# A change to a kernel

A Trainium2 kernel in raw Bass. Each change is traced through the code before it is run; then its result is given, and at the end why.

## The inputs

From the reference program:

~~~python
kernel_name = 'mk_seq_postln_d2_jaxref_r8_54e96c'
~~~

The reference program's inputs, by name, type and shape:

~~~text
L0_attn_x: float32 [2, 512, 512]
L0_attn_Wq_down: float32 [512, 64]
L0_attn_Wq_up: float32 [64, 512]
L0_attn_Wq_rope: float32 [512, 8192]
L0_attn_Wkv_down: float32 [512, 64]
L0_attn_Wk_up: float32 [64, 512]
L0_attn_Wv_up: float32 [64, 512]
L0_attn_Wk_rope: float32 [512, 64]
L0_attn_Wo: float32 [512, 512]
L0_ffn_w1: float32 [1376, 512]
L0_ffn_w3: float32 [1376, 512]
L0_ffn_w2: float32 [512, 1376]
L0_ffn_lora_A1: float32 [16, 512]
L0_ffn_lora_B1: float32 [1376, 16]
L0_ffn_lora_A3: float32 [16, 512]
L0_ffn_lora_B3: float32 [1376, 16]
L0_ffn_lora_A2: float32 [16, 1376]
L0_ffn_lora_B2: float32 [512, 16]
L1_attn_Wq: float32 [512, 4096]
L1_attn_Wk: float32 [512, 1024]
L1_attn_Wv: float32 [512, 1024]
L1_attn_Wo: float32 [4096, 512]
L1_ffn_weight: float32 [512, 512]
L1_ffn_bias: float32 [512]
L1_ffn_centroids: float32 [64, 512]
L1_ffn_assignments: int32 [512]
~~~

## The kernel

This version passes the check below. Parts that the changes do not touch are left out, as marked.

~~~python
from contextlib import ExitStack
import concourse.bass as bass
from concourse import mybir
F32 = mybir.dt.float32
F32R = mybir.dt.float32r
ACT = mybir.ActivationFunctionType
ALU = mybir.AluOpType
AXX = mybir.AxisListType.X
P = 128
T = 1024
NB = 2
S = T // NB
D = 512
DC = D // P
# ... lines 15 to 25 left out
def latent_stage(nc, ctx, dram, sb):
    own = ExitStack()
    with own:
        def buf(name, shape, dt=F32):
            return own.enter_context(nc.sbuf_tensor(name, shape, dt))
# ... lines 31 to 35 left out
        hi = {"q": sb["X"][:, :, :].bitcast(F32R).rearrange("p t n -> p (t n)").rearrange("p (m t) -> p m t", m=DC),
# ... lines 37 to 41 left out
        bank = [own.enter_context(nc.psum_tensor(f"latent_ps{i}", [P, S], F32)) for i in range(8)]
        def sem(name):
            return ctx.enter_context(nc.semaphore(name))
# ... lines 45 to 54 left out
        jobs = [("c", 0, b) for b in range(NB)] + [("r", 0, b) for b in range(NB)]
        jobs += [(k, m, b) for k in "qk" for m in range(DC) for b in range(NB)]
# ... lines 57 to 59 left out
        def _(sp):
# ... lines 61 to 65 left out
            for i, k in enumerate("qk"):
                planes = (hi[k], hi[k], lo[k]) if k == "q" else (hi[k], lo[k], hi[k])
                for m in range(DC):
                    n = 4 + (i * DC + m) * NB + NB
# ... lines 70 to 90 left out
        def _(act):
            for n, (kind, m, b) in enumerate(jobs):
                act.wait_ge(ps_full, n + 1)
                src = bank[n % 8][:, :]
                if kind == "c":
                    out = cT[:, b * S:(b + 1) * S]
                elif kind == "r":
                    out = sb["K1"][:, b, :]
                elif kind == "v":
                    out = sb["V"][:, m, :]
                else:
                    out = hi[kind][:, m, b * S:(b + 1) * S]
                act.activation(out, src, ACT.Copy).then_inc(act_done, 1)
                if kind == "r":
                    for j in range(GH):
                        act.activation(sb["KX"][0:ROPE, b, j, :], bank[n % 8][0:ROPE, :], ACT.Copy).then_inc(rope_set, 1)
            act.wait_ge(act_done, len(jobs))
            act.wait_ge(rope_set, NB * GH)
        @block.vector
        def _(dve):
            dve.wait_ge(rows_set, 2)
            for b in range(NB):
# ... lines 113 to 115 left out
            dve.wait_ge(zeros_set, 2 * NB)
            for b in range(NB):
# ... lines 118 to 120 left out
            for c in range(DC):
                dve.tensor_copy(sb["xh"][:, c, :], xT[:, c, :]).then_inc(x_split, 1)
                dve.wait_ge(x_split, 2 * c + 1)
                dve.tensor_tensor(sb["xl"][:, c, :], xT[:, c, :], sb["xh"][:, c, :], ALU.subtract).then_inc(x_split, 1)
            dve.wait_ge(x_split, 2 * DC)
            for n, (kind, m, b) in enumerate(jobs):
# ... lines 127 to 129 left out
                src = bank[n % 8]
                if kind == "c":
                    continue
                if kind == "r":
                    dve.wait_ge(rope_set, GH * (b + 1))
                    for j in range(GH):
                        ins = dve.tensor_tensor(sb["K2"][0:ROPE, b, j, :], src[0:ROPE, :], sb["K1"][0:ROPE, b, :],
                                                ALU.subtract)
                    ins.then_inc(dve_done, 3 if b == 0 else 1)
                else:
                    dve.tensor_tensor(lo[kind][:, m, b * S:(b + 1) * S], src[:, :], hi[kind][:, m, b * S:(b + 1) * S],
                                      ALU.subtract).then_inc(dve_done, 1)
            dve.wait_ge(dve_done, 4 + 4 * DC)
            dve.wait_ge(zeros_set, (2 + GH) * NB)
        @block.tensor
        def _(pe):
            pe.wait_ge(w_in, 64)
            pe.wait_ge(x_in, 16)
            for n, (kind, m, b) in enumerate(jobs):
# ... lines 149 to 152 left out
                out = bank[n % 8][:, :]
# ... lines 154 to 157 left out
                else:
# ... lines 159 to 163 left out
                    elif kind == "k":
# ... lines 165 to 170 left out
def mla_stage(nc, ctx, dram, sb, groups=NG):
    SCALE = float((HD0 + ROPE) ** -0.5)
    own = ExitStack()
    with own:
        def buf(name, shape, dt=F32):
            return own.enter_context(nc.sbuf_tensor(name, shape, dt))
        def sem(name):
            return ctx.enter_context(nc.semaphore(name))
# ... lines 179 to 203 left out
        content_in = [sem(f"content_in{b}") for b in range(NB)]
# ... lines 205 to 209 left out
        scored = sem("scored")
# ... lines 211 to 217 left out
        gate_sp, gate_pool = sem("gate_sp"), sem("gate_pool")
# ... lines 219 to 232 left out
        def _(sp):
# ... lines 234 to 247 left out
            def body(g, first, last):
                for b in range(NB):
# ... lines 250 to 252 left out
                    if b == 0 and not last:
                        sp.wait_ge(w_split, 2 * g + 2)
                        sp.sem_inc(gate_sp, 1)
# ... lines 256 to 258 left out
                    if not last:
                        sp.wait_ge(scored, 8 * (n + 1))
                        sp.sem_inc(gate_sp, 1)
# ... lines 262 to 264 left out
        def _(pool):
            def split_w(g, pair, first):
                if pair == 0:
                    pool.wait_ge(w_in, 16 * (g + 1))
                if not first:
                    pool.wait_ge(q_made, 4 * g - 1 + pair)
                    pool.sem_inc(gate_pool, 1)
                pool.tensor_copy(w_hi[:, :, pair, :], w_raw[:, :, pair, :]).then_inc(w_step, 1)
                pool.wait_ge(w_step, 2 * g + pair + 1)
                pool.tensor_tensor(w_lo[:, :, pair, :], w_raw[:, :, pair, :], w_hi[:, :, pair, :],
                                   ALU.subtract).then_inc(w_split, 1)
            def values(g, b, n, first):
                if not first:
                    pool.wait_ge(pv_made, n - 1)
                    pool.sem_inc(gate_pool, 1)
# ... lines 280 to 284 left out
            def body(g, first, last):
                values(g, 0, 2 * g, first)
                if not last:
                    split_w(g + 1, 0, False)
                values(g, 1, 2 * g + 1, first)
# ... lines 290 to 293 left out
        def _(act):
            def high(n, b, pair):
                act.wait_ge(q_made, 2 * n + pair + 1)
                for k in range(2):
                    ins = act.activation(Q2[0:ROPE, b, 2 * pair + k, :], ps_x[k * ROPE:(k + 1) * ROPE, :], ACT.Copy)
                ins.then_inc(q_high, 1)
            def exp(n, j, half):
                act.wait_ge(scored, 8 * n + 2 * j + half + 1)
                act.activation(probs[:, j, 2 * half:2 * half + 2, :], ps_score[half][:, :, :], ACT.Exp,
                               scale=SCALE).then_inc(exped, 1)
            def take_o(n):
                act.wait_ge(pv_made, n + 1)
                act.activation(oT[:, :], ps_o[:, :], ACT.Copy).then_inc(o_taken, 1)
            for pair in range(2):
                high(0, 0, pair)
            def body(g, first, last):
                for b in range(NB):
# ... lines 311 to 315 left out
                    if not (first and b == 0):
                        act.wait_ge(row_in, 16 * n)
                    act.activation(mrow[0:GH, :], ps_max[0][0:GH, :], ACT.Copy, scale=-1.0).then_inc(row_made, 1)
                    if not (first and b == 0):
# ... lines 320 to 328 left out
        def _(dve):
            def low(n, b, pair):
                dve.wait_ge(q_high, 2 * n + pair + 1)
                for k in range(2):
                    ins = dve.tensor_tensor(Q1[ROPE:P, b, 2 * pair + k, :], ps_x[k * ROPE:(k + 1) * ROPE, :],
                                            Q2[0:ROPE, b, 2 * pair + k, :], ALU.subtract)
# ... lines 335 to 339 left out
            def normalise(g, b, n):
# ... lines 341 to 344 left out
                for t in range(ST):
                    ins = dve.tensor_tensor(O[:, b * ST + t, bass.ds(g * GH * HD0, GH * HD0)].rearrange(
                        "p (h d) -> p h d", h=GH), outs[:, t, :, 0:HD0],
                        recip[:, t, :, :].broadcast_to([P, GH, HD0]), ALU.mult)
# ... lines 349 to 354 left out
            def body(g, first, last):
                for b in range(NB):
# ... lines 357 to 360 left out
                    for kind, j, t in ORDER:
# ... lines 362 to 365 left out
                        if kind == "o" and not (first and b == 0):
# ... lines 367 to 371 left out
        def _(pe):
# ... lines 373 to 392 left out
            def scores(n, b, j, half, wait_free=True):
# ... lines 394 to 405 left out
                last.then_inc(scored, 1)
# ... lines 407 to 427 left out
            def body(g, first, last):
                for b in range(NB):
                    n = 2 * g + b
                    more = not (last and b == 1)
                    before = not (first and b == 0)
# ... lines 433 to 442 left out
                    for kind, j, k in ORDER:
# ... lines 444 to 451 left out
                        if kind == "q" and more:
                            if j == 0 and before:
                                pe.wait_ge(o_made, n)
                            elif j == 0:
# ... lines 456 to 468 left out
GQ = 4
# ... lines 470 to 472 left out
def merge_heads_stage(nc, ctx, dram, sb):
    own = ExitStack()
    with own:
        def sem(name):
            return ctx.enter_context(nc.semaphore(name))
# ... lines 478 to 513 left out
        def _(act):
            for t in range(TT):
# ... lines 516 to 518 left out
                act.activation(oT[:, t % 2, :, :], turned[t % 2][:, :, :], ACT.Copy).then_inc(o_taken, 1)
        @block.vector
        def _(dve):
            dve.wait_ge(loaded, 32)
            for t in range(TT):
                dve.wait_ge(y_made, t + 1)
                dve.tensor_tensor(X[:, t, :], made[t % 2][:, :], x[:, t, :], ALU.add).then_inc(y_taken, 1)
            dve.wait_ge(y_taken, TT)
def norm_stage(nc, ctx, name, sb, out=None):
    own = ExitStack()
    with own:
        def sem(s):
            return ctx.enter_context(nc.semaphore(name + s))
# ... lines 532 to 549 left out
        def _(dve):
# ... lines 551 to 559 left out
            for t in range(TT):
                dve.tensor_scalar(X[:, t, :], X[:, t, :], moments[:, t, 0:1], dev[:, t:t + 1],
                                  ALU.subtract, ALU.mult).then_inc(normed, 1)
            if out is None:
                for t in range(TT):
                    dve.wait_ge(high, t + 1)
                    dve.tensor_tensor(sb["xl"][:, :, t * P:(t + 1) * P], turned[t % 4][:, :, :],
                                      sb["xh"][:, :, t * P:(t + 1) * P], ALU.subtract).then_inc(low, 1)
                dve.wait_ge(low, TT)
        @block.scalar
        def _(act):
# ... lines 571 to 573 left out
            if out is None:
                for t in range(TT):
                    act.wait_ge(x_turned, t + 1)
                    act.activation(sb["xh"][:, :, t * P:(t + 1) * P], turned[t % 4][:, :, :], ACT.Copy)\
# ... lines 578 to 596 left out
def swiglu_stage(nc, ctx, dram, sb):
    own = ExitStack()
    with own:
        def buf(name, shape, dt=F32):
            return own.enter_context(nc.sbuf_tensor(name, shape, dt))
        def sem(name):
            return ctx.enter_context(nc.semaphore("ffn_" + name))
# ... lines 604 to 626 left out
        taken = sem("taken")
# ... lines 628 to 645 left out
        def _(act):
            for s, (i, c) in enumerate(steps):
                act.wait_ge(folded, NC * (s + 1))
                act.activation(w_hi[:, i, c, :], raw[:, s % 2, :], ACT.Copy).then_inc(w_high, 1)
            with act.Fori(0, NB) as half:
# ... lines 651 to 658 left out
        def _(dve):
            dve.sem_inc(g_made, ONE)
            dve.sem_inc(taken, ONE)
            for s, (i, c) in enumerate(steps):
                dve.wait_ge(raw_in[s % 2], 16 * (s // 2 + 1))
                for k, (at, n) in enumerate(CUTS):
                    j = NC * s + k
                    dve.wait_ge(delta, j + 1)
                    dve.scalar_tensor_tensor(out=raw[:, s % 2, at:at + n], in0=banks[j % 8][:, 0:n], scalar=LORA_SCALE,
                                             in1=raw[:, s % 2, at:at + n], op0=ALU.mult, op1=ALU.add)\
                       .then_inc(folded, 1)
                dve.wait_ge(w_high, s + 1)
                dve.tensor_tensor(w_lo[:, i, c, :], raw[:, s % 2, :], w_hi[:, i, c, :], ALU.subtract).then_inc(w_low, 1)
            dve.wait_ge(w2_in, 16)
            for m in range(HT):
                j = NC * len(steps) + m
                dve.wait_ge(delta, j + 1)
                dve.scalar_tensor_tensor(out=w2[:, m, :], in0=banks[j % 8][:, :], scalar=LORA_SCALE,
                                         in1=w2[:, m, :], op0=ALU.mult, op1=ALU.add).then_inc(folded, 1)
            with dve.Fori(0, NB) as half:
                for m in range(HT):
                    dve.wait_ge(gated, half * HT + m + 1)
                    if m >= 2:
                        dve.wait_ge(down, ONE + half * HT + m - 1)
                    else:
                        dve.wait_ge(down, ONE + half * HT)
                    dve.tensor_tensor(g[:, m % 2, :], banks[6 + m % 2][:, :], gate[:, m % 2, :], ALU.mult)\
                       .then_inc(g_made, 1)
                dve.wait_ge(down, ONE + (half + 1) * HT)
                for t in range(ST):
                    row = X[:, bass.ds(half * ST + t, 1), :].rearrange("p a n -> p (a n)")
                    dve.tensor_tensor(row, banks[t][:, :], row, ALU.add).then_inc(taken, 1)
            dve.wait_ge(taken, ONE + TT)
        @block.tensor
        def _(pe):
            pe.sem_inc(down, ONE)
            pe.wait_ge(lora_in, 64)
            j = 0
            for i, c in steps:
                for at, n in CUTS:
                    if j >= 8:
                        pe.wait_ge(folded, j - 7)
                    pe.matmul(banks[j % 8][:, 0:n], lora_a[:, i, c * P:(c + 1) * P], lora_b[:, i, at:at + n],
                              start=True, stop=True).then_inc(delta, 1)
                    j += 1
            for m in range(HT):
                pe.wait_ge(folded, j - 7)
                pe.matmul(banks[j % 8][:, :], a2[:, m * P:(m + 1) * P], b2[:, :], start=True, stop=True)\
                  .then_inc(delta, 1)
                j += 1
            pe.wait_ge(w_low, len(steps))
            pe.wait_ge(folded, j)
            def project(half, m):
                if m >= 2:
                    pe.wait_ge(g_made, ONE + half * HT + m - 1)
                else:
                    pe.wait_ge(g_made, ONE + half * HT)
                for i in range(2):
                    k = 0
                    for w, x in ((w_hi, xh), (w_lo, xh), (w_hi, xl)):
                        for c in range(DC):
                            last = pe.matmul(banks[4 + 2 * i + m % 2][:, :], w[:, i, c, m * P:(m + 1) * P],
                                             x[:, c, bass.ds(half * S, S)], start=k == 0, stop=k == 3 * DC - 1)
                            k += 1
                last.then_inc(hidden, 1)
            with pe.Fori(0, NB) as half:
                project(half, 0)
                pe.wait_ge(taken, ONE + half * ST)
                for m in range(HT):
                    if m + 1 < HT:
                        project(half, m + 1)
                    pe.wait_ge(g_made, ONE + half * HT + m + 1)
                    for t in range(ST):
                        last = pe.matmul(banks[t][:, :], g[:, m % 2, t * P:(t + 1) * P], w2[:, m, :],
                                         start=m == 0, stop=m == HT - 1)
                    last.then_inc(down, 1)
def gqa_stage(nc, ctx, dram, sb):
    own = ExitStack()
    with own:
        def buf(name, shape, dt=F32):
            return own.enter_context(nc.sbuf_tensor(name, shape, dt))
        def psum(name, shape):
            return own.enter_context(nc.psum_tensor(name, shape, F32))
        def sem(name):
            return ctx.enter_context(nc.semaphore("gqa_" + name))
        X, xh, xl, ident = sb["X"], sb["xh"], sb["xl"], sb["ident"]
        NU = GQ * NB
        wq_raw = buf("wq_raw", [P, GQ, DC, P])
        wkv_raw = buf("wkv_raw", [P, 2, DC, P])
        wo_raw = buf("wo_raw", [P, GQ, D])
        wq = [buf(f"wq_{k}", [P, GQ, DC, P], F32R) for k in ("hi", "lo")]
        wkv = [buf(f"wkv_{k}", [P, 2, DC, P], F32R) for k in ("hi", "lo")]
        wo = [buf(f"wo_{k}", [P, GQ, D], F32R) for k in ("hi", "lo")]
        K = [buf(f"k_{k}", [P, NB, S], F32R) for k in ("hi", "lo")]
# ... lines 753 to 761 stand in the diff
        minus_max = buf("minus_max", [P, ST])
        sums = buf("sums", [P, 2, ST])
        inverse = buf("inverse", [P, ST])
        mask = buf("mask_sb", [P, 2, P], F32R)
        mask_raw = buf("mask_raw", [P, 2, P])
        ps_s = [psum(f"ps_s{i}", [P, S]) for i in range(3)]
        place = {3: (0, 0), 2: (1, 0), 0: (1, 3 * P), 1: (2, 0)}
        ps_t = [psum(f"ps_t{i}", [P, S]) for i in range(2)]
        ps_r = [psum(f"ps_r{i}", [P, S]) for i in range(2)]
        ps_o = psum("ps_o1", [P, S])
        pieces = [[(0, 0)], [(1, 0), (3, 3 * P)], [(2, 0)]]
        tables_in = sem("tables_in")
        mask_set = sem("mask_set")
        wqkv_in = sem("wqkv_in")
        wo_in = sem("wo_in")
        step = sem("step")
        wkv_split = sem("wkv_split")
        wq_split = sem("wq_split")
        wo_split = sem("wo_split")
        made = sem("made")
        taken = sem("taken")
        v_taken = sem("v_taken")
        summed = sem("summed")
        r_high = sem("r_high")
        r_low = sem("r_low")
        scored = sem("scored")
        maxed = sem("maxed")
        exped = sem("exped")
        inverted = sem("inverted")
        normed = sem("normed")
        turned = sem("turned")
        t_taken = sem("t_taken")
        pv_made = sem("pv_made")
        o_high = sem("o_high")
        o_low = sem("o_low")
        gate_sp, gate_pool = sem("gate_sp"), sem("gate_pool")
        START, PER, TAKEN = 4, 3 * NU - 4, 3 * NU - 6
        def ring_query(u): return u
        def ring_next(k): return NU + k
        def ring_out(last, j): return (NU if last else NU + 4) + j
        def take_query(u): return u - 2
        def take_next(k): return NU - 2 + k
        def take_out(last, j): return (NU - 2 if last else NU + 2) + j
        ONE = 1
        RP = NU + 2
        block = own.enter_context(nc.Block())
        def run(engine, body):
            with engine.Fori(0, NKV - 1) as kv:
                body(kv, False)
            body(NKV - 1, True)
        @block.sync
        def _(sp):
            def load_qkv(kv):
                sp.dma_start(wkv_raw[:, :, :, :], dram["wkv1"][bass.ds(kv, 1), :, :, :, :].rearrange(
                    "a p i c n -> (a p) i c n")).then_inc(wqkv_in, 16)
                sp.dma_start(wq_raw[:, :, :, :], dram["wq1"][bass.ds(kv, 1), :, :, :, :].rearrange(
                    "a p h c n -> (a p) h c n")).then_inc(wqkv_in, 16)
            def load_wo(kv):
                sp.dma_start(wo_raw[:, :, :], dram["wo1"][bass.ds(kv, 1), :, :, :].rearrange(
                    "a p h n -> (a p) h n")).then_inc(wo_in, 16)
            load_qkv(0)
            sp.dma_start(tables[:, :, :], dram["tables"].rearrange("i p s -> p i s")).then_inc(tables_in, 16)
            load_wo(0)
            def body(kv, last):
                if not last:
                    sp.wait_ge(wkv_split, 2 * (kv + 1))
                    sp.sem_inc(gate_sp, 1)
                    sp.wait_ge(wq_split, GQ * (kv + 1))
                    sp.sem_inc(gate_sp, 1)
                    load_qkv(kv + 1)
                    sp.wait_ge(wo_split, GQ * (kv + 1))
                    sp.sem_inc(gate_sp, 1)
                    load_wo(kv + 1)
            run(sp, body)
        @block.gpsimd
        def _(pool):
            pool.memset(mask_raw[:, :, :], 0.0).then_inc(mask_set, 1)
            pool.wait_ge(mask_set, 1)
            pool.affine_select(out=mask_raw[:, 0, :], in_=mask_raw[:, 0, :], compare_op=ALU.not_equal, fill=1.0,
                               base=0, pattern=[[-1, P]], channel_multiplier=1).then_inc(mask_set, 1)
            pool.affine_select(out=mask_raw[:, 1, :], in_=mask_raw[:, 1, :], compare_op=ALU.is_ge, fill=-1e30,
                               base=0, pattern=[[-1, P]], channel_multiplier=1).then_inc(mask_set, 1)
            pool.wait_ge(mask_set, 3)
            pool.tensor_copy(mask[:, :, :], mask_raw[:, :, :]).then_inc(mask_set, 1)
            def split(parts, raw, count, at_step):
                pool.sem_inc(gate_pool, 1)
                hi, lo = parts
                pool.tensor_copy(hi, raw).then_inc(step, 1)
                pool.wait_ge(step, at_step)
                pool.tensor_tensor(lo, raw, hi, ALU.subtract).then_inc(count, 1)
            EACH = 2 + 2 * GQ
            def split_kv(i, at_step):
                split([w[:, i, :, :] for w in wkv], wkv_raw[:, i, :, :], wkv_split, at_step)
            def split_q(h, at_step):
# ... lines 856 to 889 stand in the diff
                        pool.wait_ge(made, START + PER * kv)
                    if u == 3 and not last:
                        pool.wait_ge(wqkv_in, 32 * (kv + 2))
                    for kind, h in after[u]:
                        if last and kind != "o":
                            continue
                        n += 1
# ... lines 897 to 911 stand in the diff
                   .then_inc(v_taken, 1)
            def softmax(i, u):
                for k, t in enumerate((3, 2, 0, 1)):
                    act.wait_ge(maxed, ST * i + (3 if k == 1 else k + 1))
                    bank, at = place[t]
                    n = (t + 1) * P
                    act.activation(probs[:, u % 2, t, 0:n], ps_s[bank][:, at:at + n], ACT.Exp,
                                   bias=minus_max[:, t:t + 1], accum_out=sums[:, u % 2, t:t + 1]).then_inc(exped, 1)
            def take_turned(kv, u, k):
                act.wait_ge(turned, 3 * (NU * kv + u) + k + 1)
                n = S if k < 2 else 2 * P
                act.activation(probsT[:, k, 0:n], ps_t[(u + k) % 2][:, 0:n], ACT.Copy).then_inc(t_taken, 1)
            def take_outputs(kv, u):
                i = NU * kv + u
# ... lines 926 to 969 stand in the diff
                        dve.wait_ge(scored, i + 1)
                    bank, at = place[t]
                    dve.tensor_reduce(minus_max[:, t:t + 1], ps_s[bank][:, at:at + (t + 1) * P], axis=AXX, op=ALU.max,
                                      negate=True).then_inc(maxed, 1)
            def normalise(i, u):
                dve.wait_ge(exped, ONE + ST * (i + 1))
                dve.reciprocal(inverse[:, :], sums[:, u % 2, :]).then_inc(inverted, 1)
                dve.wait_ge(inverted, i + 1)
                for t in range(ST):
                    n = (t + 1) * P
                    ins = dve.tensor_scalar(probs[:, u % 2, t, 0:n], probs[:, u % 2, t, 0:n], inverse[:, t:t + 1],
                                            None, ALU.mult)
                ins.then_inc(normed, 1)
            def low_o(i, u):
                dve.wait_ge(o_high, i + 1)
                dve.tensor_tensor(O[1][:, u % 2, u // 2, :], ps_o[:, :], O[0][:, u % 2, u // 2, :], ALU.subtract)\
                   .then_inc(o_low, 1)
# ... lines 987 to 996 stand in the diff
                    dve.wait_ge(made, ring + at + 1)
# ... lines 998 to 1014 stand in the diff
                low_o(i + NU - 1, NU - 1)
                for j in range(2, TT):
                    add_out(j)
            run(dve, body)
            dve.wait_ge(taken, TAKEN * NKV)
        @block.tensor
        def _(pe):
            TERMS = ((0, 0), (1, 0), (0, 1))
            x = (xh, xl)
            def project(w, sl, b, bank):
                k = 0
                for i, j in TERMS:
                    for c in range(DC):
                        last = pe.matmul(ps_r[bank][:, :], w[i][:, sl, c, :], x[j][:, c, b * S:(b + 1) * S],
                                         start=k == 0, stop=k == 3 * DC - 1)
                        k += 1
                last.then_inc(made, 1)
            def values(b, bank):
                for t in range(ST):
                    k = 0
                    at = b * S + t * P
                    for i, j in TERMS:
                        for c in range(DC):
                            last = pe.matmul(ps_r[bank][:, t * P:(t + 1) * P], x[j][:, c, at:at + P], wkv[i][:, 1, c, :],
                                             start=k == 0, stop=k == 3 * DC - 1)
                            k += 1
                last.then_inc(made, 1)
            def scores(i, u, rope):
                b = u % 2
                pe.wait_ge(r_low, rope + 1)
                pe.wait_ge(exped, ONE + ST * i)
                for t in (3, 2, 0, 1):
                    bank, at = place[t]
                    n = (t + 1) * P
                    out = ps_s[bank][:, at:at + n]
                    for k, (q, kk) in enumerate(TERMS):
                        pe.matmul(out, Q[q][:, b, t * P:(t + 1) * P], K[kk][:, b, 0:n], start=k == 0, stop=False)
                    last = pe.matmul(ps_s[bank][:, at + n - P:at + n], mask[:, 0, :], mask[:, 1, :],
                                     start=False, stop=True)
                last.then_inc(scored, 1)
            def turn(i, u, k):
                if k == 0:
                    pe.wait_ge(normed, i + 1)
                if k == 2:
                    pe.wait_ge(t_taken, 3 * i + 1)
                for tile, at in pieces[k]:
                    for t in range(tile, ST):
                        last = pe.transpose(ps_t[(u + k) % 2][:, at + (t - tile) * P:at + (t - tile + 1) * P],
                                            probs[:, u % 2, t, tile * P:(tile + 1) * P], ident[:, :])
                last.then_inc(turned, 1)
            def outputs(i, u):
                b = u % 2
                pe.wait_ge(o_low, ONE + i)
                for k, piece in enumerate(pieces):
                    pe.wait_ge(t_taken, 3 * i + k + 1)
                    for tile, at in piece:
                        last = pe.matmul(ps_o[:, tile * P:S], V[:, b, tile, :], probsT[:, k, at:at + S - tile * P],
                                         start=tile == 0, stop=k == 2)
                last.then_inc(pv_made, 1)
            def merge(last, tk, j):
                at = ring_out(last, j)
                pe.wait_ge(taken, tk + take_out(last, j) - 1)
                k = 0
                for o, w in TERMS:
                    for h in range(GQ):
                        ins = pe.matmul(ps_r[(START + at) % 2][:, :],
                                        O[o][:, j // ST, h, (j % ST) * P:(j % ST + 1) * P], wo[w][:, h, :],
                                        start=k == 0, stop=k == 3 * GQ - 1)
                        k += 1
                ins.then_inc(made, 1)
            pe.wait_ge(mask_set, 4)
            pe.wait_ge(wkv_split, 1)
            project(wkv, 0, 0, 0)
            pe.wait_ge(wq_split, 1)
            project(wq, 0, 0, 1)
            pe.wait_ge(taken, 1)
            project(wkv, 0, 1, 0)
            pe.wait_ge(taken, 2)
            project(wq, 0, 1, 1)
            def body(kv, last):
                tk = START + TAKEN * kv
                r = START + RP * kv
                i = NU * kv
                def query(u):
# ... lines 1099 to 1101 left out
                    else:
                        pe.wait_ge(taken, tk + take_query(u) - 1)
                    project(wq, u // 2, u % 2, (START + ring_query(u)) % 2)
                scores(i, 0, r - 3)
                pe.wait_ge(wkv_split, 2 * kv + 2)
                for b in range(NB):
                    pe.wait_ge(taken, tk + b - 1)
                    values(b, (START + b) % 2)
                query(2)
                for u in range(1, NU):
# ... lines 1112 to 1114 left out
                    if u < NU - 2:
                        query(u + 2)
                    elif not last:
                        b = u % 2
                        pe.wait_ge(wkv_split, 2 * kv + 3)
                        pe.wait_ge(taken, tk + take_next(2 * b) - 1)
                        project(wkv, 0, b, (START + ring_next(2 * b)) % 2)
                        pe.wait_ge(wq_split, GQ * (kv + 1) + 1)
                        pe.wait_ge(taken, tk + take_next(2 * b + 1) - 1)
                        project(wq, 0, b, (START + ring_next(2 * b + 1)) % 2)
# ... lines 1125 to 1128 left out
                for k in range(3):
                    turn(i + NU - 1, NU - 1, k)
                pe.wait_ge(wo_split, GQ * (kv + 1))
                pe.wait_ge(o_low, ONE + i + NU - 1)
                merge(last, tk, 0)
                merge(last, tk, 1)
                outputs(i + NU - 1, NU - 1)
                merge(last, tk, 2)
                merge(last, tk, 3)
                pe.wait_ge(o_low, ONE + i + NU)
                for j in range(ST, TT):
                    merge(last, tk, j)
            run(pe, body)
def cluster_stage(nc, ctx, dram, sb):
    own = ExitStack()
    with own:
        def buf(name, shape, dt=F32):
            return own.enter_context(nc.sbuf_tensor(name, shape, dt))
        def sem(name):
            return ctx.enter_context(nc.semaphore("cl_" + name))
# ... lines 1149 to 1159 left out
        which = buf("which", [NCL, 1])
# ... lines 1161 to 1187 left out
        taken = sem("taken")
# ... lines 1189 to 1202 left out
        def _(act):
            act.wait_ge(w_in, 16)
            act.activation(wh[:, :, :], w[:, :, :], ACT.Copy).then_inc(w_done, 1)
# ... lines 1206 to 1208 left out
        def _(dve):
# ... lines 1210 to 1216 left out
            dve.tensor_tensor(cl[:, :, :], cent[:, :, :], ch[:, :, :], ALU.subtract).then_inc(cent_done, 1)
            dve.wait_ge(w_done, 1)
            dve.tensor_tensor(wl[:, :, :], w[:, :, :], wh[:, :, :], ALU.subtract).then_inc(w_done, 1)
# ... lines 1220 to 1223 left out
            dve.tensor_tensor(soft[:, :, :], ps_l[:, :, :], top[:, :, :].broadcast_to([P, TT, NCL]),
                              ALU.subtract).then_inc(shifted, 1)
            dve.wait_ge(exped, 1)
            after(dve.tensor_reduce(total[:, :, 0], soft[:, :, :], axis=AXX, op=ALU.add))
            after(dve.reciprocal(total[:, :, 0], total[:, :, 0]))
            after(dve.tensor_tensor(soft[:, :, :], soft[:, :, :], total[:, :, :].broadcast_to([P, TT, NCL]), ALU.mult))
# ... lines 1230 to 1236 left out
            dve.tensor_scalar(onehot[:, :], assign[:, :], which[:, 0:1], chosen[:, 0:1], ALU.is_equal, ALU.mult)\
# ... lines 1238 to 1240 left out
            for t in range(TT):
                dve.wait_ge(made, t + 1)
                dve.scalar_tensor_tensor(out=dense[:, t % 2, :], in0=ps_d[t % 4][:, :], scalar=query[:, t:t + 1],
                                         in1=column[:, :], op0=ALU.mult, op1=ALU.mult).then_inc(taken, 1)
                dve.wait_ge(taken, t + 1)
                dve.tensor_tensor(X[:, t, :], X[:, t, :], dense[:, t % 2, :], ALU.add).then_inc(added, 1)
            dve.wait_ge(added, TT)
        @block.tensor
        def _(pe):
# ... lines 1250 to 1266 left out
            def dense_tile(t):
                if t >= 4:
                    pe.wait_ge(taken, t - 3)
# ... lines 1270 to 1285 left out
def program(nc, dram, out):
    for name in ("content_q", "content_k"):
        dram[name] = nc.dram_tensor(name, (NH0, CROWS, T), F32, kind="Internal").ap()
    with ExitStack() as ctx:
        def keep(stack, name, shape, dt=F32):
            sb[name] = stack.enter_context(nc.sbuf_tensor(name, shape, dt))
# ... lines 1292 to 1296 left out
        with ExitStack() as layer:
            for name in ("Q1", "Q2", "K2", "KX"):
                keep(layer, name, [P, NB, GH, S], F32R)
            keep(layer, "K1", [P, NB, S], F32R)
            keep(layer, "V", [P, TT, D])
            keep(layer, "V_slot", [P, NB, ST, GH, 32])
# ... lines 1303 to 1313 left out
def layouts(i):
# ... lines 1315 to 1327 left out
    cos = np.concatenate([np.cos(angle)] * 2, 0).astype(np.float32)
    sin = np.concatenate([-np.sin(angle), np.sin(angle)], 0).astype(np.float32)
    scale = np.float32(P) ** np.float32(-0.5)
    return {
# ... lines 1332 to 1348 left out
        "tables": np.stack([cos * scale, sin * scale, cos, sin]).astype(np.float32),
# ... lines 1350 to 1354 left out
def kernel(**inputs):
# ... lines 1356 to 1365 left out
    return r.results[0]["out"].reshape(NB, S, D)
~~~

## The check

Each version is built for the chip and then run in the instruction-level simulator with its race detector on. The run must end, and the outputs must be finite and agree with the reference within bounds. A version can fail by a data race, a semaphore race, a deadlock, NaN or inf, wrong values, a read of memory that it has not written, or a refusal by the build. The simulator fills memory that was never written with NaN and refuses most reads of bytes that still belong to an earlier tile.

## Change 1, to the kernel above

~~~diff
--- before.py
+++ after.py
@@ -753,9 +753,8 @@
         Q = [buf(f"q_{k}", [P, 2, S], F32R) for k in ("hi", "lo")]
         V = buf("v1", [P, NB, ST, P])
         tables = buf("tables", [P, 4, S])
-        by_cos = buf("by_cos", [P, S])
         by_sin = buf("by_sin", [P, S])
-        roped = buf("roped", [P, S])
+        roped = buf("roped", [P, 2, S])
         probs = buf("probs1", [P, 2, ST, S])
         probsT = buf("probsT", [P, 3, S])
         O = [buf(f"o_{k}", [P, NB, GQ, S], F32R) for k in ("hi", "lo")]
@@ -856,34 +855,34 @@
                 split([w[:, h, :, :] for w in wq], wq_raw[:, h, :, :], wq_split, at_step)
             def split_o(h, at_step):
                 split([w[:, h, :] for w in wo], wo_raw[:, h, :], wo_split, at_step)
-            def rope(n, place, out, hi):
-                pool.wait_ge(taken, place + 1)
-                pool.wait_ge(r_low, n)
-                pool.tensor_tensor(roped[:, :], by_cos[:, :], by_sin[:, :], ALU.add).then_inc(summed, 1)
+            def rope(n, at, parts):
+                pool.wait_ge(summed, n + 1)
+                pool.sem_inc(gate_pool, 1)
+                pool.tensor_copy(parts[0], roped[:, at, :]).then_inc(r_high, 1)
                 pool.wait_ge(r_high, n + 1)
-                pool.tensor_tensor(out, roped[:, :], hi, ALU.subtract).then_inc(r_low, 1)
-            def rope_key(n, place, b):
-                rope(n, place, K[1][:, b, :], K[0][:, b, :])
-            def rope_query(n, place, u):
-                rope(n, place, Q[1][:, u % 2, :], Q[0][:, u % 2, :])
+                pool.tensor_tensor(parts[1], roped[:, at, :], parts[0], ALU.subtract).then_inc(r_low, 1)
+            def rope_key(n, b):
+                rope(n, 0, [k[:, b, :] for k in K])
+            def rope_query(n, u, at):
+                rope(n, at, [q[:, u % 2, :] for q in Q])
             pool.wait_ge(wqkv_in, 32)
             split_kv(0, 1)
             split_q(0, 2)
             for b in range(NB):
-                rope_key(2 * b, 2 * b, b)
-                rope_query(2 * b + 1, 2 * b + 1, b)
+                rope_key(2 * b, b)
+                rope_query(2 * b + 1, b, 1)
             split_kv(1, 3)
             for h in range(1, GQ):
                 split_q(h, 3 + h)
             def body(kv, last):
                 r = START + RP * kv
-                tk = START + TAKEN * kv
                 s = 2 + GQ + EACH * kv
                 n = 0
                 after = {2: [("o", 0)], 3: [("o", 1), ("kv", 0)], 4: [("o", 2), ("q", 0)],
                          5: [("o", 3), ("q", 1)], 6: [("kv", 1)], 7: [("q", 2)]}
                 for u in range(2, NU):
-                    rope_query(r + u - 2, tk + take_query(u), u)
+                    pool.wait_ge(scored, NU * kv + u - 1)
+                    rope_query(r + u - 2, u, u % 2)
                     if u == 2:
                         pool.wait_ge(wo_in, 16 * (kv + 1))
                         pool.sem_inc(gate_pool, 1)
@@ -897,15 +896,13 @@
                         {"o": split_o, "kv": split_kv, "q": split_q}[kind](h, s + n)
                 if not last:
                     for b in range(NB):
-                        rope_key(r + NU - 2 + 2 * b, tk + take_next(2 * b), b)
-                        rope_query(r + NU - 1 + 2 * b, tk + take_next(2 * b + 1), b)
+                        pool.wait_ge(scored, NU * kv + NU - 1 + b)
+                        rope_key(r + NU - 2 + 2 * b, b)
+                        rope_query(r + NU - 1 + 2 * b, b, 1)
                     split_q(3, s + n + 1)
             run(pool, body)
         @block.scalar
         def _(act):
-            def rope_high(n, out):
-                act.wait_ge(summed, n + 1)
-                act.activation(out, roped[:, :], ACT.Copy).then_inc(r_high, 1)
             def values(kv, b):
                 act.wait_ge(made, START + PER * kv + b + 1)
                 act.activation(V[:, b, :, :], ps_r[(START + b) % 2][:, :].rearrange("p (t n) -> p t n", t=ST), ACT.Copy)\
@@ -926,44 +923,35 @@
                 act.wait_ge(pv_made, i + 1)
                 act.activation(O[0][:, u % 2, u // 2, :], ps_o[:, :], ACT.Copy).then_inc(o_high, 1)
             act.sem_inc(exped, ONE)
-            for b in range(NB):
-                rope_high(2 * b, K[0][:, b, :])
-                rope_high(2 * b + 1, Q[0][:, b, :])
             def body(kv, last):
-                r = START + RP * kv
                 i = NU * kv
                 softmax(i, 0)
                 values(kv, 0)
                 values(kv, 1)
-                rope_high(r, Q[0][:, 0, :])
                 for u in range(1, NU):
                     take_turned(kv, u - 1, 0)
                     take_turned(kv, u - 1, 1)
                     softmax(i + u, u)
                     take_turned(kv, u - 1, 2)
-                    if u < NU - 2:
-                        rope_high(r + u, Q[0][:, u % 2, :])
-                    elif not last:
-                        rope_high(r + NU - 2 + 2 * (u % 2), K[0][:, u % 2, :])
                     take_outputs(kv, u - 1)
-                    if u >= NU - 2 and not last:
-                        rope_high(r + NU - 1 + 2 * (u % 2), Q[0][:, u % 2, :])
                 for k in range(3):
                     take_turned(kv, NU - 1, k)
                 take_outputs(kv, NU - 1)
             run(act, body)
         @block.vector
         def _(dve):
-            def rope(n, ring, bank, keys, first=False):
+            def rope(n, ring, bank, keys, take, at, early=0):
                 dve.wait_ge(made, ring + 1)
-                if not first:
-                    dve.wait_ge(summed, n)
+                if not early:
+                    dve.wait_ge(r_low, n - 1)
                 cos, sin = tables[:, 2 * keys, :], 2 * keys + 1
                 ps = ps_r[bank]
                 h = P // 2
                 dve.tensor_tensor(by_sin[0:h, :], ps[h:P, :], tables[0:h, sin, :], ALU.mult)
                 dve.tensor_tensor(by_sin[h:P, :], ps[0:h, :], tables[h:P, sin, :], ALU.mult)
-                dve.tensor_tensor(by_cos[:, :], ps[:, :], cos, ALU.mult).then_inc(taken, 1)
+                dve.tensor_tensor(roped[:, at, :], ps[:, :], cos, ALU.mult).then_inc(taken, 1)
+                dve.wait_ge(taken, take + 1)
+                dve.tensor_tensor(roped[:, at, :], roped[:, at, :], by_sin[:, :], ALU.add).then_inc(summed, 1)
             def maxima(i, u):
                 for k, t in enumerate((3, 2, 0, 1)):
                     if k == 0:
@@ -987,10 +975,11 @@
             dve.sem_inc(o_low, ONE)
             dve.wait_ge(tables_in, 16)
             for n in range(START):
-                rope(n, n, n % 2, 1 - n % 2, n == 0)
+                rope(n, n, n % 2, 1 - n % 2, n, n % 2, n < 2)
             def body(kv, last):
                 r = START + RP * kv
                 ring = START + PER * kv
+                tk = START + TAKEN * kv
                 i = NU * kv
                 def add_out(j):
                     at = ring_out(last, j)
@@ -998,17 +987,17 @@
                     dve.tensor_tensor(X[:, j, :], ps_r[(START + at) % 2][:, :], X[:, j, :], ALU.add).then_inc(taken, 1)
                 maxima(i, 0)
                 normalise(i, 0)
-                rope(r, ring + ring_query(2), (START + ring_query(2)) % 2, 0)
+                rope(r, ring + ring_query(2), (START + ring_query(2)) % 2, 0, tk, 0)
                 for u in range(1, NU):
                     maxima(i + u, u)
                     normalise(i + u, u)
                     if u < NU - 2:
-                        rope(r + u, ring + ring_query(u + 2), (START + ring_query(u + 2)) % 2, 0)
+                        rope(r + u, ring + ring_query(u + 2), (START + ring_query(u + 2)) % 2, 0, tk + u, u % 2)
                         low_o(i + u - 1, u - 1)
                     else:
                         for k in range(2) if not last else ():
                             at = 2 * (u % 2) + k
-                            rope(r + NU - 2 + at, ring + ring_next(at), (START + ring_next(at)) % 2, 1 - k)
+                            rope(r + NU - 2 + at, ring + ring_next(at), (START + ring_next(at)) % 2, 1 - k, tk + take_next(at), k)
                         low_o(i + u - 1, u - 1)
                 add_out(0)
                 add_out(1)
~~~

### Trace

1. Hunks in order.
 - Buffers: `by_cos` goes, `by_sin` stays single, `roped` becomes `[P, 2, S]`.
 - Pool: `rope` becomes a copy from `roped[:, at, :]` into `parts[0]` (`r_high`) and a subtract into `parts[1]` (`r_low`), gated by `summed`. New waits on `scored` precede writes of `Q` and `K`.
 - ACT: `rope_high` and all its calls go, with their waits on `summed`.
 - DVE: `rope` writes the cosine product into `roped[:, at, :]`, waits on `taken`, adds `by_sin` in place and increments `summed`. The opening wait is `r_low >= n - 1`, skipped for n < 2.
 - Calls pass new `take` and slot arguments; `tk` is defined in the DVE body.

2. Space and operands. One [P, 512] fp32 buffer leaves and one slot of the same size arrives, so SBUF is level. The Pool reads `roped` and writes `K` and `Q`, all in SBUF, so the rule in the Trainium skill's PSUM page against GpSimd touching PSUM is kept. `tensor_copy` into F32R on the Pool is the form `split` uses for `hi`. PSUM is still read only by DVE here, one PSUM input per instruction. The in-place add has both inputs starting at partition 0.

3. Slot agreement. With `GQ = 4` and `NB = 2`, `NU = 8`, `RP = 10`, `START = 4`. DVE startup ropes 0..3 use slots 0,1,0,1; the Pool reads key 0 at slot 0, query 1 at slot 1, key 2 at 0, query 3 at 1. In body kv = 0, r = 4: DVE ropes 4..9 use slots 0,1,0,1,0,1. The Pool calls `rope_query(r + u - 2, u, u % 2)` for u = 2..7, indices 4..9, same slots. The next-group ropes 10..13 use 0,1,0,1 on both sides. As r is always even, the slot is n % 2 throughout.

4. Can DVE overwrite a slot the Pool still reads? Rope n reuses the slot of rope n - 2. `dve.wait_ge(r_low, n - 1)` means subtracts 0..n-2 have completed. For n = 2 this is `r_low >= 1`, which covers rope 0; for n = 13 it is 12, covering rope 11. Ropes 0 and 1 have no earlier user. The line holds.

5. Counts in the new DVE self-wait. At startup, rope n waits `taken >= n + 1` after its own increment. In the body `tk = 4 + 18*kv`; rope r waits tk + 1, rope r + u waits tk + u + 1, and the next-group ropes use `take_next(at) = 6 + at`, following exactly six earlier increments. Eight `add_out` increments follow: 6 + 4 + 8 = 18 = `TAKEN`. In the last group the four are skipped and `take_out` starts at NU - 2 = 6, which fits. All printed `taken` increments of this stage are on DVE. The wait makes the cosine product visible, and the earlier `by_sin` writes on the strict-FIFO queue precede it; `maxima` and `normalise` count completions of several writes through the last one similarly.

6. Does the Pool write `Q` hi while PE reads it? Query u overwrites slot u % 2, last read by `scores(i + u - 2, ...)`, whose completion brings `scored` to NU*kv + u - 1. That is the wait: for u = 2, kv = 0 it is 1; for u = 7 it is 6. For the next group's b = 0, the last readers of `K[:, 0]` and `Q[:, 0]` are the scores of u = 6, giving count 7 = NU - 1. For b = 1 the count is 8. `scored` is incremented on the last matmul, and the tensor page says matmuls complete in order. The low parts are covered by the same waits.

7. Is a new value ready when PE reads it? `scores` waits on `r_low`, incremented by the Pool's subtract, and `pool.wait_ge(r_high, n + 1)` comes before that subtract. Both parts have landed by then. At kv = 0, `r - 3 = 1` needs `r_low >= 2`, ropes 0 and 1. At kv = 1, r = 14 needs rope 11, which is query b = 0 of the next group. The rope argument for u >= 1 is in left-out lines.

8. Could the new waits form a cycle? At startup DVE rope 2 needs Pool rope 0, which needs only `summed >= 1`. In the body, rope r + u comes after `maxima(i + u, u)`, so score i + u is done; it needs Pool query u, which asks for score i + u - 2. At u = 6, rope r + 7 needs `r_low >= r + 6`, so Pool query 7, which asks for score 5, already done. At u = 7, rope r + 8 needs Pool key r + 6, which asks for score 6. Rope r + 9 needs Pool query r + 7, with that same score wait. The Pool's key b = 1 asks for score 7, which PE forms from query 7. The split waits among these calls retain their positions; the old ACT copy also followed the softmax of that score, so scores were already a precondition. No cycle appears in the printed lines.

9. Removed ACT calls: do they take needed order with them? `softmax`, `take_turned`, `take_outputs` and `values` keep their own waits on `maxed`, `turned`, `pv_made` and `made`. None relied on `summed`. `r_high` now has a single producer, the Pool.

10. `by_sin` is the tight place. Formerly DVE waited on `summed >= n` before rewriting it. Now rope n + 1 can write `by_sin[0:h, :]` right behind rope n's add, which reads it, as with startup ropes 0 and 1 or the two ropes at u = 6. `r_low >= n` covers only the add of rope n - 1. Is that write-after-read ordered? Both are on VectorE. The Vector page gives a strict FIFO queue and warns about a same-engine read of freshly written data; this is the opposite direction. The later instruction enters the same pipeline after the earlier one, at the same partitions and offsets, so its write of an element trails the earlier read. The warned read-after-write is met by the `taken` wait. The Trainium skill does not say how a write behind a read is checked, so some doubt stays here.

11. The Pool's successive ropes write different `Q`/`K` regions, and the only same-buffer read-after-write in its `rope` has the `r_high` wait. `roped` is written by DVE alone; the Pool reads only after `summed >= n + 1`.

12. Weighing: slots, counts and cross-engine hazards close with explicit waits. The riskiest new access is the rewrite of `by_sin` behind the add on the same queue, which rests on VectorE's in-order execution; a race report there is the main alternative. The forecast is a pass.

Verdict before the run: it passes the check (chance of passing: 69 in 100).

### Result

The version failed with a data race.

~~~text
RaceCondition: Single-core race (core 0)
WRITE(by_sin) without proper synchronization with prior op READ(by_sin) which is DVE instruction #1797, but this WRITE is only synchronized with DVE instructions through #1796.
Prior Instruction I-4135 : DVE TensorTensor wait:S[gqa_taken]>=1 out=[dt.float32@roped_set:[[1024, 128], [1, 512]]] in=[dt.float32@roped_set:[[1024, 128], [1, 512]], dt.float32@by_sin_set:[[512, 128], [1, 512]]] op=AluOpType.add  update:S[gqa_summed]++1
Current Instruction I-4137 : DVE TensorTensor wait:S[gqa_made]>=2 out=[dt.float32@by_sin_set:[[512, 64], [1, 512]]] in=[dt.float32@ps_r1_set+32768:[[512, 64], [1, 512]], dt.float32@tables_set+512:[[2048, 64], [1, 512]]] op=AluOpType.mult 
~~~

## Trying a fix

Step 10 named this hazard but wrongly trusted queue order. DVE #1797 is rope 0's add; the racing write, I-4137, is rope 1's, whose `made` wait is 2. `gqa_taken` covers only #1796. Waiting for `summed >= n + 1` after the add protects every rewrite.

~~~diff
--- before.py
+++ after.py
@@ -953,4 +953,5 @@
                 dve.wait_ge(taken, take + 1)
                 dve.tensor_tensor(roped[:, at, :], roped[:, at, :], by_sin[:, :], ALU.add).then_inc(summed, 1)
+                dve.wait_ge(summed, n + 1)
             def maxima(i, u):
                 for k, t in enumerate((3, 2, 0, 1)):
~~~

Rope n's add brings `summed` to n + 1, so the new wait proves that its read of `by_sin` is complete before any later rope writes there, in every group. It waits only on DVE's own preceding add, so it adds no cycle and no space. The index n already counts the Pool's matching wait. A second race hidden in the Pool's new accesses remains possible, but the printed waits support a pass. Chance of passing: 88 in 100.

The patched version passed the check.

The pass confirms that the added wait, the only edit, closes the reported race; the patched version was not run on a chip. It cures the fault and keeps the change whole. The wait also orders each add before DVE's next instruction, such as a maximum, though only the next rope needs the order. The try's "covers only #1796" is too narrow: the message says "through #1796", so earlier instructions count too.

## Why change 1 failed

The rule comes from the message: a `by_sin` write must be synchronised with the prior read, even on one DVE queue. In the passing kernel `dve.wait_ge(summed, n)` protected the buffer, with `summed` raised by the Pool's add.

On a chip, by the Vector page's model, the racing write is held. Its PSUM input starts at row 64, in quadrant 2. The last PSUM read, `ps[:, :]`, started in quadrant 0, so the write starts only after every earlier Vector instruction has finished.

The trace in hindsight. Step 10 closed the pair wrongly with "so its write of an element trails the earlier read". It took FIFO order and an assumed pipeline order for synchronisation, and treated the old wait on `summed`, which it had noted, as not needed. It credited strict FIFO for VectorE to the Vector page; that statement stands on the PSUM and TensorE pages. Same-engine waits such as `dve.wait_ge(x_split, 2 * c + 1)` show the read-after-write case, but the removed `pool.wait_ge(r_low, n)` showed the write-after-read one: the Pool's own subtract, which reads `roped`, raised `r_low`, and the Pool waited for it before it rewrote `roped`. The held rule, which does give a chip ordering at the reported pair, was not used.

Step 5 erred on `maxima`: every `tensor_reduce` there increments `maxed`, so it does not count several writes through the last one. `normalise` does. Step 5 also leaned on FIFO for the `by_sin` writes; the message's wording shows that the checker accepts the `taken` wait as covering them.

To carry over. When a read moves onto VectorE and VectorE later rewrites the single buffer, recount whether a semaphore wait or an explicit drain before the rewrite covers that read's completion; on VectorE, queue order alone does not satisfy this checker.
